# A change to a kernel

A Trainium2 kernel in Tile for eight cores. Each change is traced through the code before it is run; then its result is given, and at the end why.

## The inputs

From the reference program:

~~~python
kernel_name = 'mk_xattn_ffn_d2_seqx_r4_b75a77'
~~~

The reference program's inputs, by name, type and shape, before any split over the cores:

~~~text
x: bfloat16 [16, 256, 256]
ctx_1024: bfloat16 [16, 256, 256]
L0_ffn_gate_w: bfloat16 [256, 8]
L0_ffn_gate_b: bfloat16 [8]
L0_ffn_w1: bfloat16 [8, 256, 1024]
L0_ffn_b1: bfloat16 [8, 1024]
L0_ffn_w2: bfloat16 [8, 1024, 256]
L0_ffn_b2: bfloat16 [8, 256]
L1_xattn_w_q: bfloat16 [256, 256]
L1_xattn_w_kv: bfloat16 [512, 256]
L1_xattn_w_out: bfloat16 [256, 256]
L1_xattn_b_out: bfloat16 [256]
L1_ffn_w1: bfloat16 [1024, 256]
L1_ffn_b1: bfloat16 [1024]
L1_ffn_w2: bfloat16 [256, 1024]
L1_ffn_b2: bfloat16 [256]
~~~

## The kernel

This version passes the check below.

~~~python
import ml_dtypes
import numpy as np
from concourse import mybir
F32 = mybir.dt.float32
BF16 = mybir.dt.bfloat16
U32 = mybir.dt.uint32
F16 = mybir.dt.float16
ACTF = mybir.ActivationFunctionType
OP = mybir.AluOpType
AX = mybir.AxisListType
H, DK, D, E, FF, HID = 16, 16, 256, 8, 1024, 1024
EPS = 1e-5
def input_shard_spec():
    every = ("core_a", "core_b", "hbm")
    return {"x": (every, None, None), "ctx_1024": (every, None, None)}
def kernel(tc, ins, outs):
    nc = tc.nc
    V, S, G, T = nc.vector, nc.scalar, nc.gpsimd, nc.tensor
    out = outs[0]
    from contextlib import ExitStack
    with ExitStack() as stack:
        cpool = stack.enter_context(tc.tile_pool(name="consts", bufs=1))
        wk = stack.enter_context(tc.tile_pool(name="work", bufs=2))
        ps = stack.enter_context(tc.psum_pool(name="psum", bufs=1))
        def const(shape, dt, name):
            return cpool.tile(shape, dt, name=name)
        xf = ins["x"][:, :, :].flatten_outer_dims()
        cf = ins["ctx_1024"][:, :, :].flatten_outer_dims()
        xsb = const([128, 4, D], BF16, "xsb")
        csb = const([128, 4, D], BF16, "csb")
        ctxT = const([128, 2, 512], BF16, "ctxT")
        wqT = const([128, 2, D], BF16, "wqT")
        wkvT = const([128, 2, 2 * D], BF16, "wkvT")
        woT = const([128, 2, D], BF16, "woT")
        w1fT = const([128, 2, HID], BF16, "w1fT")
        w2fT = const([128, 8, D], BF16, "w2fT")
        b1T = const([128, 1, 64], BF16, "b1T")
        par = (np.arange(128) // 16) % 2
        cst = np.concatenate([np.stack([1.0 - par, par], 1), np.tile(np.arange(8.0), (128, 1)),
                              np.full((128, 4), -0.5)], 1).astype(np.float32)
        cst_t = nc.inline_tensor(cst, name="c_misc")
        ident_t = nc.inline_tensor(np.eye(128).astype(ml_dtypes.bfloat16), name="c_ident")
        cm = const([128, 14], F32, "cm")
        pmask, iota8, mhalf = cm[:, 0:2], cm[:, 2:10], cm[:, 10:14]
        identb = const([128, 128], BF16, "identb")
        gw = const([128, 2, E], BF16, "gw")
        gb = const([128, E], BF16, "gb")
        b2e = const([E, D], BF16, "b2e")
        bo = const([128, D], BF16, "bo")
        b2f = const([128, D], BF16, "b2f")
        b1f = const([128, 8], BF16, "b1f")
        w1_sb = [const([128, 2, FF], BF16, f"w1_{e}") for e in range(E)]
        w2_sb = [const([128, 8, D], BF16, f"w2_{e}") for e in range(E)]
        v0 = const([128, 4, H, 17], BF16, "v0")
        v1 = const([128, 4, H, 17], BF16, "v1")
        zero = const([128, 512], BF16, "zero")
        def load_expert(e):
            nc.sync.dma_start(out=w1_sb[e][:], in_=ins["L0_ffn_w1"][e, :, :].rearrange("(c p) f -> p c f", p=128))
            nc.sync.dma_start(out=w2_sb[e][:], in_=ins["L0_ffn_w2"][e, :, :].rearrange("(c p) d -> p c d", p=128))
        def load_rows(q, dst, src, hb):
            q.dma_start(out=dst[:, 2 * hb:2 * hb + 2, :],
                        in_=src[hb * 256:(hb + 1) * 256, :].rearrange("(b p) d -> p b d", p=128))
        load_rows(nc.scalar, xsb, xf, 0)
        nc.sync.dma_start_transpose(out=ctxT[:], in_=cf)
        nc.scalar.dma_start(out=cm[:], in_=cst_t[:])
        nc.scalar.dma_start(out=identb[:], in_=ident_t[:])
        load_rows(nc.scalar, csb, cf, 0)
        load_rows(nc.scalar, xsb, xf, 1)
        load_rows(nc.scalar, csb, cf, 1)
        nc.sync.dma_start_transpose(out=wkvT[:], in_=ins["L1_xattn_w_kv"][:, :])
        nc.sync.dma_start_transpose(out=wqT[:], in_=ins["L1_xattn_w_q"][:, :])
        nc.scalar.dma_start(out=gw[:], in_=ins["L0_ffn_gate_w"][:, :].rearrange("(c p) e -> p c e", p=128))
        nc.scalar.dma_start(out=gb[:], in_=ins["L0_ffn_gate_b"][:].partition_broadcast(128))
        nc.sync.dma_start_transpose(out=b1T[:], in_=ins["L0_ffn_b1"][:, :].rearrange("e (c p) -> (e c) p", p=128))
        load_expert(0)
        load_expert(1)
        nc.sync.dma_start(out=b2e[:], in_=ins["L0_ffn_b2"][:, :])
        nc.sync.dma_start(out=bo[:], in_=ins["L1_xattn_b_out"][:].partition_broadcast(128))
        nc.sync.dma_start(out=b2f[:], in_=ins["L1_ffn_b2"][:].partition_broadcast(128))
        nc.sync.dma_start(out=b1f[:], in_=ins["L1_ffn_b1"][:].rearrange("(c p) -> p c", p=128))
        for e in range(2, E):
            load_expert(e)
        nc.sync.dma_start_transpose(out=woT[:], in_=ins["L1_xattn_w_out"][:, :])
        nc.sync.dma_start_transpose(out=w1fT[:], in_=ins["L1_ffn_w1"][:, :])
        nc.sync.dma_start_transpose(out=w2fT[:], in_=ins["L1_ffn_w2"][:, :])
        x1 = const([128, 4, D], F32, "x1")
        acc = const([128, 4, D], F32, "acc")
        x3 = x1
        send = const([128, 4, D], BF16, "send")
        k1T = const([128, 2, 512], BF16, "k1T")
        w2q = const([128, 8, D], BF16, "w2q")
        bqh = const([128, D], F16, "bqh")
        b1c = const([128, 64], F32, "b1c")
        b1fc = const([128, 8], F32, "b1fc")
        def mm(shape, dt=F32):
            return ps.tile(shape, dt, name="mm", tag="mm", bufs=2)
        def layernorm(src, nb, dst):
            st = wk.tile([128, nb, 6], F32, name="st", tag="st")
            mv = wk.tile([128, nb, 2], F32, name="mv", tag="mv")
            for i in range(nb):
                V.bn_stats(out=st[:, i, :], in_=src[:, i, :])
                V.bn_aggr(out=mv[:, i, :], in_=st[:, i, :])
            rs = wk.tile([128, nb], F32, name="rs", tag="rs")
            G.tensor_scalar(out=rs[:], in0=mv[:, :, 1], scalar1=EPS, scalar2=None, op0=OP.add)
            G.tensor_tensor(out=rs[:], in0=rs[:], in1=mhalf[:, :nb], op=OP.pow)
            for i in range(nb):
                V.tensor_scalar(out=dst[:, i, :], in0=src[:, i, :], scalar1=mv[:, i, 0:1], scalar2=rs[:, i:i + 1],
                                op0=OP.subtract, op1=OP.mult)
        def transposes(src, nb):
            t = mm([128, 1024], BF16)
            for c in range(2):
                for i in range(nb):
                    o = (c * nb + i) * 128
                    T.transpose(t[:, o:o + 128], src[:, i, c * 128:(c + 1) * 128], identb[:])
            return t[:, :2 * nb * 128].rearrange("p (c n) -> p c n", c=2)
        def masked(psrc, qm):
            for c in range(2):
                for k in range(2):
                    if c == 0:
                        V.tensor_scalar(out=qm[c][:, k, :], in0=psrc[:, c, :], scalar1=pmask[:, k:k + 1],
                                        scalar2=None, op0=OP.mult)
                    else:
                        S.activation(out=qm[c][:, k, :], in_=psrc[:, c, :], func=ACTF.Copy, scale=pmask[:, k:k + 1])
        def qtiles(nq):
            return [wk.tile([128, 2, nq], BF16, name=f"qm{c}", tag=f"qm{c}") for c in range(2)]
        def quant43(src, dst, n, nonneg):
            u = wk.tile([128, n], F32, name="fq_u", tag="fqu")
            s = wk.tile([128, n], F32, name="fq_s", tag="fqs")
            q = wk.tile([128, n], BF16, name="fq_q", tag="fqq")
            mag = src
            if not nonneg:
                V.scalar_tensor_tensor(out=u[:], in0=src, scalar=-1.0, in1=src, op0=OP.mult, op1=OP.max)
                mag = u[:]
            V.tensor_scalar(out=u[:], in0=mag, scalar1=2.0 ** -6, scalar2=2.0 ** 20, op0=OP.max, op1=OP.mult)
            V.tensor_tensor(out=s[:], in0=src, in1=u[:], op=OP.add)
            V.tensor_tensor(out=q[:], in0=s[:], in1=u[:], op=OP.subtract)
            V.tensor_scalar(out=dst, in0=q[:], scalar1=2.0 ** 120, scalar2=2.0 ** -120, op0=OP.mult, op1=OP.mult)
        def attention(qm, kT, vaug, b0, nb, avs):
            nq = nb * 128
            kc, vb = (b0 // 2) * 256, (b0 // 2) * 2
            units = [(c, rp, kb) for c in range(2) for rp in range(2) for kb in range(2)]
            exs = {}
            def qk(u):
                c, rp, kb = units[u]
                sc = ps.tile([128, 2, 512], F32, name="sc", tag="sc", bufs=2)
                for j in range(2):
                    r = (2 * rp + j) * 32
                    T.matmul(sc[:, j, :2 * nq], lhsT=kT[r:r + 32, c, kc + kb * 128:kc + kb * 128 + 128],
                             rhs=qm[c][r:r + 32, :, :], start=True, stop=True)
                ex = wk.tile([128, 2, 512], BF16, name="ex", tag="ex", bufs=3)
                S.activation(out=ex[:, :, :2 * nq], in_=sc[:, :, :2 * nq], func=ACTF.Exp, scale=0.25)
                exs[u] = ex
            def av(u):
                c, rp, kb = units[u]
                ex = exs.pop(u)
                if u == 0:
                    for i in range(nb):
                        avs.append(ps.tile([128, H * 17], F32, name=f"av{i}", tag="av", bufs=2))
                for j in range(2):
                    for par in range(2):
                        h = c * 8 + (2 * rp + j) * 2 + par
                        for i in range(nb):
                            T.matmul(avs[i][:, h * 17:(h + 1) * 17],
                                     lhsT=ex[:, j, par * nq + i * 128:par * nq + (i + 1) * 128],
                                     rhs=vaug[:, vb + kb, h, :], start=(u == 0 and j == 0 and par == 0),
                                     stop=(u == 7 and j == 1 and par == 1), skip_group_check=True)
            steps = [lambda: qk(0)]
            for u in range(8):
                if u < 7:
                    steps.append(lambda u=u: qk(u + 1))
                steps.append(lambda u=u: av(u))
            return steps
        def normalize(av, dst):
            a = av[:].rearrange("p (h d) -> p h d", d=17)
            rc = wk.tile([128, H, 1], F32, name="rc", tag="rc")
            V.reciprocal(out=rc[:], in_=a[:, :, 16:17])
            V.tensor_tensor(out=dst, in0=a[:, :, 0:16], in1=rc[:].to_broadcast([128, H, 16]), op=OP.mult)
        def attn0(g):
            b0, nb = 2 * g, 2
            xn = wk.tile([128, nb, D], BF16, name="xn", tag="xn")
            layernorm(xsb[:, b0:b0 + nb, :], nb, xn)
            qm = qtiles(nb * 128)
            avs = []
            def begin():
                masked(transposes(xn, nb), qm)
            def end():
                for i in range(nb):
                    nrm = wk.tile([128, H, 16], F32, name="nrm", tag="nrm")
                    normalize(avs[i], nrm[:])
                    V.tensor_tensor(out=x1[:, b0 + i, :], in0=nrm[:].rearrange("p h d -> p (h d)"),
                                    in1=xsb[:, b0 + i, :], op=OP.add)
            return [begin], attention(qm, ctxT, v0, b0, nb, avs), [end]
        def prep_kv():
            def kstep(oc):
                p = mm([128, 512])
                for c in range(2):
                    T.matmul(p[:], lhsT=wkvT[:, c, oc * 128:(oc + 1) * 128], rhs=ctxT[:, c, :],
                             start=(c == 0), stop=(c == 1))
                V.tensor_copy(out=k1T[:, oc, :], in_=p[:])
            def vstep(b):
                p = mm([128, D])
                for c in range(2):
                    T.matmul(p[:], lhsT=ctxT[:, c, b * 128:(b + 1) * 128], rhs=wkvT[:, c, D:],
                             start=(c == 0), stop=(c == 1))
                V.tensor_copy(out=v1[:, b, :, 0:16], in_=p[:].rearrange("p (h d) -> p h d", h=H))
            return [lambda: kstep(0), lambda: kstep(1)] + [lambda b=b: vstep(b) for b in range(4)]
        def prep_ffn():
            def small():
                V.tensor_copy(out=bqh[:], in_=b2f[:])
                V.tensor_copy(out=b1fc[:], in_=b1f[:])
            def wstep(k):
                quant43(w2fT[:, 2 * k:2 * k + 2, :].rearrange("p j n -> p (j n)"),
                        w2q[:, 2 * k:2 * k + 2, :].rearrange("p j n -> p (j n)"), 512, False)
            return [small] + [lambda k=k: wstep(k) for k in range(4)]
        def route(b0, nb):
            st = {}
            nq = nb * 128
            w = wk.tile([128, nb, E], F32, name="wr", tag="wr")
            xT = wk.tile([128, 2, nq], BF16, name="xT", tag="xT")
            def ln():
                xnf = wk.tile([128, nb, D], F32, name="xnf", tag="xnf", bufs=1)
                layernorm(x1[:, b0:b0 + nb, :], nb, xnf)
                st["hi"] = hi = wk.tile([128, nb, D], BF16, name="hi", tag="xn")
                st["lo"] = lo = wk.tile([128, nb, D], BF16, name="lo", tag="lo", bufs=1)
                V.tensor_copy(out=hi[:], in_=xnf[:])
                V.tensor_tensor(out=lo[:], in0=xnf[:], in1=hi[:], op=OP.subtract)
            def thi():
                V.tensor_copy(out=xT[:], in_=transposes(st["hi"], nb))
            def tlo():
                st["xTl"] = xTl = wk.tile([128, 2, nq], BF16, name="xTl", tag="xTl", bufs=1)
                V.tensor_copy(out=xTl[:], in_=transposes(st["lo"], nb))
            def logits():
                lgp = mm([128, nb, E])
                for i in range(nb):
                    k = 0
                    for src in (xT, st["xTl"]):
                        for c in range(2):
                            T.matmul(lgp[:, i, :], lhsT=src[:, c, i * 128:(i + 1) * 128], rhs=gw[:, c, :],
                                     start=(k == 0), stop=(k == 3))
                            k += 1
                lg = wk.tile([128, nb, E], F32, name="lg", tag="lg")
                V.tensor_tensor(out=lg[:], in0=lgp[:], in1=gb[:].unsqueeze(1).to_broadcast([128, nb, E]), op=OP.add)
                m1 = wk.tile([128, nb, 8], F32, name="m1", tag="m1")
                i1 = wk.tile([128, nb, 8], U32, name="i1", tag="i1")
                fi = wk.tile([128, nb, 2], F32, name="fi", tag="fi")
                oh = wk.tile([128, nb, E], F32, name="oh", tag="oh")
                for i in range(nb):
                    V.max(out=m1[:, i, :], in_=lg[:, i, :])
                    V.max_index(out=i1[:, i, :], in_max=m1[:, i, :], in_values=lg[:, i, :])
                V.tensor_copy(out=fi[:], in_=i1[:, :, 0:2])
                dd = wk.tile([128, nb], F32, name="dd", tag="dd")
                V.tensor_tensor(out=dd[:], in0=m1[:, :, 1], in1=m1[:, :, 0], op=OP.subtract)
                th = wk.tile([128, nb], F32, name="th", tag="th")
                S.activation(out=th[:], in_=dd[:], func=ACTF.Tanh, scale=0.5)
                w1c = wk.tile([128, nb], F32, name="w1c", tag="w1c")
                w2c = wk.tile([128, nb], F32, name="w2c", tag="w2c")
                V.tensor_scalar(out=w1c[:], in0=th[:], scalar1=-0.5, scalar2=0.5, op0=OP.mult, op1=OP.add)
                V.tensor_scalar(out=w2c[:], in0=th[:], scalar1=0.5, scalar2=0.5, op0=OP.mult, op1=OP.add)
                for i in range(nb):
                    V.tensor_scalar(out=oh[:, i, :], in0=iota8, scalar1=fi[:, i, 0:1], scalar2=w1c[:, i:i + 1],
                                    op0=OP.is_equal, op1=OP.mult)
                    V.tensor_scalar(out=w[:, i, :], in0=iota8, scalar1=fi[:, i, 1:2], scalar2=w2c[:, i:i + 1],
                                    op0=OP.is_equal, op1=OP.mult)
                V.tensor_tensor(out=w[:], in0=w[:], in1=oh[:], op=OP.add)
                st["wb"] = wb = wk.tile([128, nb, E], BF16, name="wb", tag="wb")
                V.tensor_copy(out=wb[:], in_=w[:])
            def bias():
                t = mm([128, 1024], BF16)
                for i in range(nb):
                    T.transpose(t[:E, i * 128:(i + 1) * 128], st["wb"][:, i, :], identb[:])
                st["wT"] = wT = wk.tile([E, nq], BF16, name="wT", tag="wT")
                V.tensor_copy(out=wT[:], in_=t[:E, :nq])
            def bias2():
                p = mm([128, nb, D])
                for i in range(nb):
                    T.matmul(p[:, i, :], lhsT=st["wT"][:, i * 128:(i + 1) * 128], rhs=b2e[:], start=True, stop=True)
                V.tensor_tensor(out=acc[:, b0:b0 + nb, :], in0=p[:], in1=x1[:, b0:b0 + nb, :], op=OP.add)
            return xT, w, [ln, thi, tlo, logits], [bias, bias2]
        def moe(b0, nb, xT, w):
            nq = nb * 128
            hs = {}
            def stage1(e, t):
                if t == 0:
                    hs[e] = wk.tile([128, 8, nq], BF16, name="hT", tag="hT")
                p = ps.tile([128, 4, nq], F32, name="hp", tag="sc", bufs=2)
                for j in range(4):
                    fc = t * 4 + j
                    for c in range(2):
                        T.matmul(p[:, j, :], lhsT=w1_sb[e][:, c, fc * 128:(fc + 1) * 128], rhs=xT[:, c, :],
                                 start=(c == 0), stop=(c == 1))
                for j in range(4):
                    fc = t * 4 + j
                    S.activation(out=hs[e][:, fc, :], in_=p[:, j, :], func=ACTF.Gelu,
                                 bias=b1c[:, e * 8 + fc:e * 8 + fc + 1])
            def stage2(e, i):
                p = mm([128, D])
                for fc in range(8):
                    T.matmul(p[:], lhsT=hs[e][:, fc, i * 128:(i + 1) * 128], rhs=w2_sb[e][:, fc, :],
                             start=(fc == 0), stop=(fc == 7))
                V.scalar_tensor_tensor(out=acc[:, b0 + i, :], in0=p[:], scalar=w[:, i, e:e + 1],
                                       in1=acc[:, b0 + i, :], op0=OP.mult, op1=OP.add)
            steps = []
            for e in range(E + 1):
                for t in range(2):
                    if e < E:
                        steps.append(lambda e=e, t=t: stage1(e, t))
                    if e and t < nb:
                        steps.append(lambda e=e, t=t: stage2(e - 1, t))
            return steps
        def attn1(b0, nb):
            nq = nb * 128
            qm = qtiles(nq)
            st = {}
            avs = []
            def ln():
                st["xn"] = xn = wk.tile([128, nb, D], BF16, name="xn2", tag="xn")
                layernorm(acc[:, b0:b0 + nb, :], nb, xn)
            def tr():
                st["xT"] = xT = wk.tile([128, 2, nq], BF16, name="x2T", tag="x2T", bufs=1)
                V.tensor_copy(out=xT[:], in_=transposes(st["xn"], nb))
            def q():
                p = mm([128, 2, nq])
                for oc in range(2):
                    for c in range(2):
                        T.matmul(p[:, oc, :], lhsT=wqT[:, c, oc * 128:(oc + 1) * 128], rhs=st["xT"][:, c, :],
                                 start=(c == 0), stop=(c == 1))
                masked(p[:], qm)
            def nrm():
                st["o"] = o = wk.tile([128, nb, D], BF16, name="o", tag="o")
                for i in range(nb):
                    normalize(avs[i], o[:, i, :].rearrange("p (h d) -> p h d", h=H))
            def otr():
                st["oT"] = oT = wk.tile([128, 2, nq], BF16, name="oT", tag="oT", bufs=1)
                V.tensor_copy(out=oT[:], in_=transposes(st["o"], nb))
            def oproj():
                pp = mm([128, nb, D])
                for i in range(nb):
                    for c in range(2):
                        T.matmul(pp[:, i, :], lhsT=st["oT"][:, c, i * 128:(i + 1) * 128], rhs=woT[:, c, :],
                                 start=(c == 0), stop=(c == 1))
                V.tensor_tensor(out=x3[:, b0:b0 + nb, :], in0=pp[:], in1=acc[:, b0:b0 + nb, :], op=OP.add)
            return [ln, tr, q], attention(qm, k1T, v1, b0, nb, avs), [nrm, otr, oproj]
        def ffn1(b0, nb, use_act):
            nq = nb * 128
            st = {}
            def ln():
                st["xn"] = xn = wk.tile([128, nb, D], BF16, name="xn3", tag="xn")
                layernorm(x3[:, b0:b0 + nb, :], nb, xn)
            def tr():
                st["xT"] = xT = wk.tile([128, 2, nq], BF16, name="x3T", tag="x3T", bufs=1)
                V.tensor_copy(out=xT[:], in_=transposes(st["xn"], nb))
            def up(t):
                if t == 0:
                    st["hq"] = wk.tile([128, 8, nq], BF16, name="hq", tag="hT")
                n = 512 // nq
                r = wk.tile([128, n, nq], F32, name="r", tag="r")
                p = mm([128, n, nq])
                for j in range(n):
                    fc = t * n + j
                    for c in range(2):
                        T.matmul(p[:, j, :], lhsT=w1fT[:, c, fc * 128:(fc + 1) * 128], rhs=st["xT"][:, c, :],
                                 start=(c == 0), stop=(c == 1))
                for j in range(n):
                    fc = t * n + j
                    if use_act and j % 4 < 3:
                        S.activation(out=r[:, j, :], in_=p[:, j, :], func=ACTF.Relu, bias=b1fc[:, fc:fc + 1])
                    else:
                        V.tensor_scalar(out=r[:, j, :], in0=p[:, j, :], scalar1=b1fc[:, fc:fc + 1],
                                        scalar2=0.0, op0=OP.add, op1=OP.max)
                quant43(r[:].rearrange("p j n -> p (j n)"),
                        st["hq"][:, t * n:(t + 1) * n, :].rearrange("p j n -> p (j n)"), 512, True)
            def down(i):
                p = mm([128, D])
                for fc in range(8):
                    T.matmul(p[:], lhsT=st["hq"][:, fc, i * 128:(i + 1) * 128], rhs=w2q[:, fc, :],
                             start=(fc == 0), stop=(fc == 7))
                y = wk.tile([128, D], F16, name="y", tag="y")
                V.tensor_tensor(out=y[:], in0=p[:], in1=bqh[:], op=OP.add)
                V.tensor_tensor(out=send[:, b0 + i, :], in0=y[:], in1=x3[:, b0 + i, :], op=OP.add)
            return [ln, tr], [lambda t=t: up(t) for t in range(nq // 64)], [lambda i=i: down(i) for i in range(nb)]
        def bias_out(b0, nb):
            for i in range(nb):
                G.tensor_tensor(out=acc[:, b0 + i, :], in0=acc[:, b0 + i, :], in1=bo[:], op=OP.add)
        def run(steps):
            for f in steps:
                f()
        def weave(main, fill, every=1, start=0):
            fill = list(fill)
            for k, f in enumerate(main):
                f()
                if k >= start and (k - start) % every == 0 and fill:
                    fill.pop(0)()
            run(fill)
        def start():
            V.memset(zero[:], 0.0)
            G.memset(v0[:, :, :, 16:17], 1.0)
            p = mm([128, 512])
            for _ in range(16):
                T.matmul(p[:], lhsT=zero[:, 0:128], rhs=zero[:], start=True, stop=True)
        def vcopy(g):
            c4 = csb[:, 2 * g:2 * g + 2, :].rearrange("p b (h d) -> p b h d", h=H)
            if g == 0:
                S.activation(out=v0[:, 0:2, :, 0:16], in_=c4, func=ACTF.Copy)
            else:
                G.tensor_copy(out=v0[:, 2:4, :, 0:16], in_=c4)
        with tc.manual_schedule(engines={mybir.EngineType.PE, mybir.EngineType.Activation, mybir.EngineType.DVE,
                                         mybir.EngineType.Pool}):
            start()
            a0b, a0m, a0e = attn0(0)
            vcopy(0)
            run(a0b)
            a1b, a1m, a1e = attn0(1)
            vcopy(1)
            G.memset(v1[:, :, :, 16:17], 1.0)
            weave(a0m, a1b + prep_kv(), every=2, start=3)
            V.tensor_copy(out=b1c[:], in_=b1T[:, 0, :])
            run(a0e)
            xT0, w0, r0a, r0b = route(0, 2)
            r0a[0]()
            weave(a1m, r0a[1:], every=2, start=6)
            run(a1e)
            xT1, w1_, r1a, r1b = route(2, 2)
            weave(moe(0, 2, xT0, w0), r0b + r1a + r1b + prep_ffn(), every=2, start=0)
            q0b, q0m, q0e = attn1(0, 2)
            f0a, f0u, f0d = ffn1(0, 2, False)
            q0b[0]()
            bias_out(0, 2)
            m1 = moe(2, 2, xT1, w1_)
            run(m1[:2])
            q0b[1]()
            run(m1[2:4])
            q0b[2]()
            run(m1[4:6])
            run(q0m)
            q0e[0]()
            run(m1[6:8])
            q0e[1]()
            run(m1[8:10])
            q0e[2]()
            f0a[0]()
            run(m1[10:13])
            f0a[1]()
            weave(m1[13:], f0u + f0d, every=3, start=1)
            t = [attn1(b, 1) for b in (2, 3)]
            f = [ffn1(b, 1, True) for b in (2, 3)]
            t[0][0][0]()
            t[1][0][0]()
            bias_out(2, 2)
            run(t[0][0][1:])
            run(t[1][0][1:])
            run(t[0][1])
            t[0][2][0]()
            m = t[1][1]
            run(m[:6])
            t[0][2][1]()
            run(m[6:8])
            t[0][2][2]()
            f[0][0][0]()
            run(m[8:])
            t[1][2][0]()
            f[0][0][1]()
            run(f[0][1][:1])
            t[1][2][1]()
            run(f[0][1][1:])
            t[1][2][2]()
            f[1][0][0]()
            run(f[0][2])
            f[1][0][1]()
            run(f[1][1])
            run(f[1][2])
        every = const([128, 8, 4 * D], BF16, "every")
        with tc.collective(replica_groups=[list(range(8))], shared_outs=[every[:]], sems=1) as cc:
            (recv,) = cc.sems
            cc.remote_dma_broadcast_einops(every[:], send[:].rearrange("p b d -> p (b d)"), remote_sem=recv,
                                           repeat="R p f -> S p R f")
            cc.wait_inc(recv, 16, acquire=[every[:]])
        of = out[:, :, :].flatten_outer_dims().rearrange("(r b p) d -> p r b d", p=128, b=4)
        ev = every[:].rearrange("p r (b d) -> p r b d", b=4)
        for r in range(8):
            (nc.sync if r % 2 else nc.scalar).dma_start(out=of[:, r], in_=ev[:, r])
~~~

## The check

Each version is built for the chip and then run in the instruction-level simulator with its race detector on. The run must end, and the outputs must be finite and agree with the reference within bounds. A version can fail by a data race, a semaphore race, a deadlock, NaN or inf, wrong values, a read of memory that it has not written, or a refusal by the build. The simulator fills memory that was never written with NaN and refuses most reads of bytes that still belong to an earlier tile. Tile gives a tile its slot at its first write; tiles of one tag take their slots in the order in which the code first writes them, while other ready work may be reordered; a deadlock over slots is found when the kernel is built.

## Change 1, to the kernel above

~~~diff
--- before.py
+++ after.py
@@ -164,17 +164,16 @@
                                      lhsT=ex[:, j, par * nq + i * 128:par * nq + (i + 1) * 128],
                                      rhs=vaug[:, vb + kb, h, :], start=(u == 0 and j == 0 and par == 0),
                                      stop=(u == 7 and j == 1 and par == 1), skip_group_check=True)
-            steps = [lambda: qk(0)]
-            for u in range(8):
-                if u < 7:
-                    steps.append(lambda u=u: qk(u + 1))
-                steps.append(lambda u=u: av(u))
-            return steps
-        def normalize(av, dst):
-            a = av[:].rearrange("p (h d) -> p h d", d=17)
-            rc = wk.tile([128, H, 1], F32, name="rc", tag="rc")
-            V.reciprocal(out=rc[:], in_=a[:, :, 16:17])
-            V.tensor_tensor(out=dst, in0=a[:, :, 0:16], in1=rc[:].to_broadcast([128, H, 16]), op=OP.mult)
+            return [(lambda u=u: qk(u), lambda u=u: av(u)) for u in range(8)]
+        def normalize(avs, dsts):
+            rcs = []
+            for av in avs:
+                a = av[:].rearrange("p (h d) -> p h d", d=17)
+                rcs.append(wk.tile([128, H, 1], F32, name="rc", tag="rc"))
+                V.reciprocal(out=rcs[-1][:], in_=a[:, :, 16:17])
+            for av, rc, dst in zip(avs, rcs, dsts):
+                a = av[:].rearrange("p (h d) -> p h d", d=17)
+                V.tensor_tensor(out=dst, in0=a[:, :, 0:16], in1=rc[:].to_broadcast([128, H, 16]), op=OP.mult)
         def attn0(g):
             b0, nb = 2 * g, 2
             xn = wk.tile([128, nb, D], BF16, name="xn", tag="xn")
@@ -184,10 +183,10 @@
             def begin():
                 masked(transposes(xn, nb), qm)
             def end():
-                for i in range(nb):
-                    nrm = wk.tile([128, H, 16], F32, name="nrm", tag="nrm")
-                    normalize(avs[i], nrm[:])
-                    V.tensor_tensor(out=x1[:, b0 + i, :], in0=nrm[:].rearrange("p h d -> p (h d)"),
+                nrm = [wk.tile([128, H, 16], F32, name="nrm", tag="nrm") for _ in range(nb)]
+                normalize(avs, [n[:] for n in nrm])
+                for i in range(nb):
+                    V.tensor_tensor(out=x1[:, b0 + i, :], in0=nrm[i][:].rearrange("p h d -> p (h d)"),
                                     in1=xsb[:, b0 + i, :], op=OP.add)
             return [begin], attention(qm, ctxT, v0, b0, nb, avs), [end]
         def prep_kv():
@@ -274,7 +273,7 @@
                 p = mm([128, nb, D])
                 for i in range(nb):
                     T.matmul(p[:, i, :], lhsT=st["wT"][:, i * 128:(i + 1) * 128], rhs=b2e[:], start=True, stop=True)
-                V.tensor_tensor(out=acc[:, b0:b0 + nb, :], in0=p[:], in1=x1[:, b0:b0 + nb, :], op=OP.add)
+                V.tensor_tensor(out=acc[:, b0:b0 + nb, :], in0=p[:], in1=acc[:, b0:b0 + nb, :], op=OP.add)
             return xT, w, [ln, thi, tlo, logits], [bias, bias2]
         def moe(b0, nb, xT, w):
             nq = nb * 128
@@ -298,14 +297,20 @@
                     T.matmul(p[:], lhsT=hs[e][:, fc, i * 128:(i + 1) * 128], rhs=w2_sb[e][:, fc, :],
                              start=(fc == 0), stop=(fc == 7))
                 V.scalar_tensor_tensor(out=acc[:, b0 + i, :], in0=p[:], scalar=w[:, i, e:e + 1],
-                                       in1=acc[:, b0 + i, :], op0=OP.mult, op1=OP.add)
+                                       in1=(acc if e else x1)[:, b0 + i, :], op0=OP.mult, op1=OP.add)
             steps = []
-            for e in range(E + 1):
+            for e in range(E):
                 for t in range(2):
-                    if e < E:
-                        steps.append(lambda e=e, t=t: stage1(e, t))
-                    if e and t < nb:
-                        steps.append(lambda e=e, t=t: stage2(e - 1, t))
+                    steps.append(lambda e=e, t=t: stage1(e, t))
+                    if e and (e < E - 1 or nb == 1):
+                        if t < nb:
+                            steps.append(lambda e=e, t=t: stage2(e - 1, t))
+                    elif e and t:
+                        steps.append(lambda e=e: stage2(e - 1, 0))
+            steps.append(lambda: stage2(E - 1, 0))
+            for e in (E - 2, E - 1):
+                for i in range(1, nb):
+                    steps.append(lambda e=e, i=i: stage2(e, i))
             return steps
         def attn1(b0, nb):
             nq = nb * 128
@@ -327,8 +332,7 @@
                 masked(p[:], qm)
             def nrm():
                 st["o"] = o = wk.tile([128, nb, D], BF16, name="o", tag="o")
-                for i in range(nb):
-                    normalize(avs[i], o[:, i, :].rearrange("p (h d) -> p h d", h=H))
+                normalize(avs, [o[:, i, :].rearrange("p (h d) -> p h d", h=H) for i in range(nb)])
             def otr():
                 st["oT"] = oT = wk.tile([128, 2, nq], BF16, name="oT", tag="oT", bufs=1)
                 V.tensor_copy(out=oT[:], in_=transposes(st["o"], nb))
@@ -384,13 +388,20 @@
         def run(steps):
             for f in steps:
                 f()
-        def weave(main, fill, every=1, start=0):
-            fill = list(fill)
+        def place(main, at):
             for k, f in enumerate(main):
+                for h in at.pop(k, []):
+                    h()
                 f()
-                if k >= start and (k - start) % every == 0 and fill:
-                    fill.pop(0)()
-            run(fill)
+            for k in sorted(at):
+                run(at[k])
+        def pipe(units, ahead=2):
+            steps = [u[0] for u in units[:ahead]]
+            for k, u in enumerate(units):
+                if k + ahead < len(units):
+                    steps.append(units[k + ahead][0])
+                steps.append(u[1])
+            return steps
         def start():
             V.memset(zero[:], 0.0)
             G.memset(v0[:, :, :, 16:17], 1.0)
@@ -412,60 +423,41 @@
             a1b, a1m, a1e = attn0(1)
             vcopy(1)
             G.memset(v1[:, :, :, 16:17], 1.0)
-            weave(a0m, a1b + prep_kv(), every=2, start=3)
+            xT0, w0, r0a, r0b = route(0, 2)
+            kv = prep_kv()
+            place(pipe(a0m + a1m), {
+                8: a1b, 10: [kv[0]], 12: [kv[1]], 14: [kv[2]],
+                18: a0e + [kv[3]], 20: r0a[:1] + [kv[4]], 22: [kv[5]], 27: r0a[1:2], 29: r0a[2:3], 31: r0a[3:]})
             V.tensor_copy(out=b1c[:], in_=b1T[:, 0, :])
-            run(a0e)
-            xT0, w0, r0a, r0b = route(0, 2)
-            r0a[0]()
-            weave(a1m, r0a[1:], every=2, start=6)
             run(a1e)
             xT1, w1_, r1a, r1b = route(2, 2)
-            weave(moe(0, 2, xT0, w0), r0b + r1a + r1b + prep_ffn(), every=2, start=0)
+            pf = prep_ffn()
+            m0 = moe(0, 2, xT0, w0)
+            m1 = moe(2, 2, xT1, w1_)
+            place(m0, {3: r1a[:1], 5: r0b[:1], 7: r0b[1:], 8: r1a[1:2], 9: r1a[2:3], 11: r1a[3:4], 15: r1b[:1],
+                       13: pf[:1], 14: pf[1:2], 16: pf[2:3], 18: pf[3:4], 20: pf[4:5]})
             q0b, q0m, q0e = attn1(0, 2)
             f0a, f0u, f0d = ffn1(0, 2, False)
             q0b[0]()
             bias_out(0, 2)
-            m1 = moe(2, 2, xT1, w1_)
-            run(m1[:2])
-            q0b[1]()
-            run(m1[2:4])
-            q0b[2]()
-            run(m1[4:6])
-            run(q0m)
-            q0e[0]()
-            run(m1[6:8])
-            q0e[1]()
-            run(m1[8:10])
-            q0e[2]()
-            f0a[0]()
-            run(m1[10:13])
-            f0a[1]()
-            weave(m1[13:], f0u + f0d, every=3, start=1)
+            m1[0]()
+            r1b1 = r1b[1]
+            place(m1[1:], {5: q0b[1:2], 7: q0b[2:3], 9: pipe(q0m) + q0e[:1], 8: [r1b1], 11: q0e[1:2], 13: q0e[2:3] + f0a[:1],
+                           17: f0a[1:2], 19: f0u[:1], 21: f0u[1:2], 23: f0u[2:3], 25: f0u[3:4]})
             t = [attn1(b, 1) for b in (2, 3)]
             f = [ffn1(b, 1, True) for b in (2, 3)]
             t[0][0][0]()
             t[1][0][0]()
+            run(f0d)
             bias_out(2, 2)
             run(t[0][0][1:])
-            run(t[1][0][1:])
-            run(t[0][1])
-            t[0][2][0]()
-            m = t[1][1]
-            run(m[:6])
-            t[0][2][1]()
-            run(m[6:8])
-            t[0][2][2]()
-            f[0][0][0]()
-            run(m[8:])
-            t[1][2][0]()
-            f[0][0][1]()
-            run(f[0][1][:1])
-            t[1][2][1]()
-            run(f[0][1][1:])
-            t[1][2][2]()
-            f[1][0][0]()
+            place(pipe(t[0][1] + t[1][1]), {
+                6: t[1][0][1:2], 8: t[1][0][2:3], 18: t[0][2][:1], 21: t[0][2][1:2], 23: t[0][2][2:3] + f[0][0][:1],
+                29: f[0][0][1:2], 31: f[0][1][:1], 33: f[0][1][1:]})
+            run(t[1][2])
+            run(f[1][0][:1])
             run(f[0][2])
-            f[1][0][1]()
+            run(f[1][0][1:])
             run(f[1][1])
             run(f[1][2])
         every = const([128, 8, 4 * D], BF16, "every")
~~~

### Trace

1. Hunks in order.
 - `attention` now returns eight pairs `(qk(u), av(u))`.
 - `normalize` takes lists; tag `rc`, reads tag `av`.
 - `attn0.end` makes two `nrm` tiles before normalizing.
 - `bias2` reads `acc` in place of `x1`.
 - `stage2` reads `x1` for e = 0; the tail order of `moe` changes (tags `hT`, `sc`, `mm`).
 - `attn1.nrm` uses the list form of `normalize`.
 - `weave` is replaced by `place` and `pipe`.
 - The main sequence is re-placed: `kv`, `r0a`, `r0b`, `r1a`, `r1b`, `q0*`, `f0*` and the last two single blocks; `f0d` now runs after the whole of `m1`.

2. `pipe` with ahead 2: qk(0), qk(1), then qk(k+2), av(k). So av(k) sits at index 3+2k while k+2 is in range. Tag `sc` has 2 buffers; qk(2) needs the release of qk(0)'s tile, which the Exp reads. `ex` has 3 buffers; at most three are live (u, u+1, u+2). No circle arises here.

3. `a0m + a1m` is 16 units. av(7) is index 17, and `18: a0e` runs before step 18, so both `av` tiles are normalized before index 19, where the second attention first writes its `av` tiles (2 buffers, 2 used by the first). `a1b` runs before step 8; the first qk to use its `qm` is qk(8) at index 14. `r0a[0]` at 20 reads `x1[:, 0:2]`, written by `a0e` at 18. The order holds.

4. `normalize`: two `rc` tiles live at once, tag `rc`, pool default 2. Two `nrm` tiles, also 2. In `attn0(1)` the earlier ones are already consumed. The operands are the same as before: PSUM `av` as one input, SBUF `rc` as the other, on VectorE; only one tensor input is in PSUM. Legal.

5. Who writes `acc` before `bias2` reads it? For nb = 2 the `moe` list is: 0 s1(0,0), 1 s1(0,1), 2 s1(1,0), 3 s2(0,0), 4 s1(1,1), 5 s2(0,1), then four steps per e. s2(0,i) writes `acc` from `(acc if e else x1)`. In `m0`, `7: r0b[1:]` comes after index 5. In `m1`, `place(m1[1:], {... 8: [r1b1]})` means before m1 index 9, after index 5. So each `acc` block is written before being read, and the sum is the same apart from the order of addition.

6. Tail of the `moe` list, nb = 2. e = 1..6 occupy 2+4(e-1) onward: e = 5 is 18..21 (s1(5,0), s2(4,0), s1(5,1), s2(4,1)), e = 6 is 22..25 (s1(6,0), s2(5,0), s1(6,1), s2(5,1)). For e = 7, `e < E - 1` is false and nb is 2, so 26 s1(7,0), 27 s1(7,1), 28 s2(6,0). Then 29 s2(7,0), 30 s2(6,1), 31 s2(7,1). The new order keeps both h[6] and h[7] live at index 29.

7. Does tag `hT` have room for that? `hs[e] = wk.tile([128, 8, nq], BF16, name="hT", tag="hT")` carries no `bufs`, so it takes the pool's `bufs=2`. In `m0`, h[7] is first written at 26, after s2(5,1) at 25 has let h[5] go; h[6] and h[7] then fill the two slots, and both are released at the end. `m0` closes.

8. In `m1`, another tile shares the tag: `st["hq"] = wk.tile([128, 8, nq], BF16, name="hq", tag="hT")` in `up(0)`. `19: f0u[:1]` counts in `m1[1:]`, so it runs before m1 index 20. `f0u` has 256//64 = 4 steps, all placed by key 25, before m1 index 26. The readers of `hq` are `down`, in `run(f0d)`, which stands after `place(m1[1:], ...)` and thus after m1 index 31.

9. Slots over `m1`, by first write: h[4] in A (index 14), h[5] in B (18), `hq` next (before 20). `hq` waits for s2(4,1) at 21; its mm tile follows s2(4,0)'s and up(0)'s, whose VectorE readers (the accumulate, the bias-and-max) precede the waiting quantize write. So PE reaches 21 and `hq` gets A. h[6] (22) waits for h[5], released by s2(5,1) at 25; PE can pass s1(6,0) and s1(6,1), which only need `sc` slots freed by earlier Gelus, and s2(5,0), s2(5,1) read the finished h[5]. h[6] gets B.

10. h[7], first written by the Gelu of s1(7,0) at 26, needs a slot. A is held by `hq` until `f0d`. B is held by h[6] until its last reader, s2(6,1), at 30. s2(7,0) at 29 has `lhsT=hs[e][:, fc, ...]` with e = 7, so PE waits there for the Gelus of h[7]. Those wait for h[6] to be released by index 30, which PE issues after 29.

11. Can reordering break the circle? `tc.manual_schedule` lists PE, so the code order holds there. The Trainium skill, in its TensorE page, also says that MATMULs start and complete in program order; only weight loads are pulled ahead. Even apart from that, the `mm` tile of s2(7,0) must be first written before that of s2(6,1). The other slot does not help: `down(0)` comes later still on PE. The old order put s2(6,1) before any s2(7,·), so the same sharing of `hT` with `hq` resolved.

12. Remaining places, briefly. `wT` and `wb` of route 1 are written at m0 15 and read at m1 9, with no third tile of the tag between. `t[1][0][1:2]` at 6 and `[2:3]` at 8 precede qk(8) at 14. `f0d` before `bias_out(2, 2)` touches `send`, disjoint from `acc[:, 2:4]`. Nothing here fails earlier or of another kind.

13. Weighing: the circle h[7] ← h[6] released ← s2(6,1) ← s2(7,0) ← h[7], with `hq` pinning the other slot, is fixed by code order and does not depend on timing. It is a deadlock over slots, to be found while the kernel is built. No race or wrong value was found that would be met first.

Verdict before the run: it deadlocks (chance of passing: 4 in 100).

### Result

The version deadlocked.

~~~text
concourse.bass_interp.DeadlockException: Deadlock detected!
Tile hT_1616 (needed by I-1626, InstActivation from kernel.py::292) is waiting for a slot of tag 'hT' (without tag= or offset=, a tile's tag is its name) of pool 'work' (bufs=2); all of that tag's slots are held by hT_1539, hq_1485.
If the tiles on a line above must be live at the same time, raise bufs= for their tag or give some of them another tag.
Core 0, ins I-1627, InstActivation from kernel.py::292 deadlocked waiting for instruction I-1626, InstActivation from kernel.py::292 to start in instruction I-1627
Core 0, ins I-1628, InstActivation from kernel.py::292 deadlocked waiting for instruction I-1627, InstActivation from kernel.py::292 to start in instruction I-1628
Core 0, ins I-1641, InstActivation from kernel.py::292 deadlocked waiting 
~~~

## Trying a fix

Steps 9 and 10 found this: hT_1616 is h[7], refused because hT_1539, likely h[6], and hq_1485 hold both slots of 'hT'. The change's moe tail is wanted, so hq gets its own tag; that leaves both slots to the two live h tiles.

~~~diff
--- before.py
+++ after.py
@@ -356,5 +356,5 @@
             def up(t):
                 if t == 0:
-                    st["hq"] = wk.tile([128, 8, nq], BF16, name="hq", tag="hT")
+                    st["hq"] = wk.tile([128, 8, nq], BF16, name="hq", tag="hq")
                 n = 512 // nq
                 r = wk.tile([128, n, nq], F32, name="r", tag="r")
~~~

With hq apart, h[7] takes the slot of h[5], which s2(5,1) frees at index 25. The three hq tiles need at most two slots, since f0d comes before f[1]. The new tag costs 2 x 4096 bytes per partition; roughly 172 KiB was in use of about 208, so it fits. A fault in the last placements that the deadlock hid remains possible, but the rc, av, ex, x3T and oT tags recount cleanly. Chance of passing: 89 in 100.

The patched version passed the check.

The run confirms that the deadlock is gone and that the patched version's later placements hold in the check; it was not run on a chip. The patch cures the fault: it adds no order and keeps the new `moe` tail, the early `f0u` and the late `f0d`. It gives up 8192 bytes of SBUF per partition. Putting `stage2(6, 1)` back before `stage2(7, 0)` would be another place to mend; that was not tried.

## Why change 1 failed

Tiles of one tag share that tag's slots, and a slot passes on only when its holder's last reader is done. The code sets this with `tag="hT"` and the pool's `bufs=2`. In the passing kernel `stage2(6, 1)` preceded every `stage2(7, ...)`, so while `hq` held one slot, the other could still pass on. The build stops here, so there is no program to run on a chip.

The trace in hindsight. The forecast was right, and by the cause reported. The deciding steps that hold are 6 and 8 to 11.

Step 12 is false where it says route 1's `wb` and `wT` are "written at m0 15 and read at m1 9". `15: r1b[:1]` runs `bias`, which reads `wb` and writes `wT`; `wb` is written by `logits` at `11: r1a[3:4]`, and only `wT` is read at m1 9.

The failing run settles that the circle is real. The patched version, which changes only the tag of `hq`, passed, so that sharing was needed for the deadlock.

To carry over. When a reordering lets two tiles of a tag overlap longer, list every other tile with that tag, here `hq` under `hT`, and check that at least one slot's holder can be released without anything that waits for the new tile: here its last reader must not stand behind the first reader of the tile that waits. The deadlock needs every slot of the tag to be blocked.
